# A change to a kernel

A Trainium2 kernel in raw Bass. Each change is traced through the code before it is run; then its result is given, and at the end why.

## The inputs

The reference program's inputs, by name, type and shape:

~~~text
x: float32 [3125, 256]
src: int32 [53125]
dst: int32 [53125]
edge_attr_4: float32 [53125, 4]
edge_weight1: float32 [53125, 1]
L0_gnn_W1l: float32 [256, 256]
L0_gnn_b1l: float32 [256]
L0_gnn_W1r: float32 [256, 256]
L0_gnn_W2l: float32 [256, 256]
L0_gnn_b2l: float32 [256]
L0_gnn_W2r: float32 [256, 256]
L1_gnn_W: float32 [256, 512]
L1_gnn_b: float32 [256]
L2_gnn_mlp_w: float32 [5, 512, 256]
L2_gnn_mlp_b: float32 [5, 256]
L2_gnn_ew1: float32 [5, 1, 128]
L2_gnn_ew2: float32 [5, 3, 128]
L2_gnn_bn_g: float32 [5, 256]
L2_gnn_bn_b: float32 [5, 256]
L3_gnn_W1: float32 [256, 256]
L3_gnn_a1_src: float32 [4, 64]
L3_gnn_a1_dst: float32 [4, 64]
L3_gnn_b1: float32 [256]
L3_gnn_ln_g: float32 [256]
L3_gnn_ln_b: float32 [256]
L3_gnn_W2: float32 [256, 256]
L3_gnn_a2_src: float32 [1, 256]
L3_gnn_a2_dst: float32 [1, 256]
L3_gnn_b2: float32 [256]
~~~

## The kernel

This version passes the check below. Parts that the changes do not touch are left out, as marked.

~~~python
import concourse.bass as bass
from concourse import mybir
from contextlib import ExitStack
FP32 = mybir.dt.float32
BF16 = mybir.dt.bfloat16
I32 = mybir.dt.int32
ALU = mybir.AluOpType
ACT = mybir.ActivationFunctionType
AX = mybir.AxisListType
ds = bass.ds
P = 128
FAR = 1e30
STAGE = 6
class Chain:
    def __init__(self, eng, sem, start=0):
        self.eng, self.sem, self.start, self.n = eng, sem, start, 0
    def step(self, ins):
        ins.then_inc(self.sem, 1)
        self.n += 1
        self.eng.wait_ge(self.sem, self.start + self.n)
def gnn_stack(nc, x, src, dst, edge_attr, edge_w, w0al, b0a, w0ar, w0bl, b0b, w0br, w1, b1,
              mlp_w, mlp_b, ew1, ew2, bn_g, bn_b, gw1, ga1s, ga1d, gb1, ln_g, ln_b, gw2, ga2s, ga2d, gb2,
              out, recs, tab256, tab257, tab260):
    N, F = x.shape
    E = src.shape[0]
    NB = -(-N // P)
    TAIL = N - (NB - 1) * P
    EP = 125
    EC = E // EP
    assert EP * EC == E
    GE = 2 * P
    NG = (E + NB * (GE - 1)) // GE
    NG = -(-NG // 8) * 8
    LOOPS = 625
    LB = -(-LOOPS // P)
    L = mlp_w.shape[0]
    FH = F // 2
    HEADS, HD = ga1s.shape
    LN_EPS = 1e-5
    W260 = F + 4
    ctx = ExitStack()
    with ctx:
        def sb(name, shape, dt=FP32):
            return ctx.enter_context(nc.sbuf_tensor(name, shape, dt))
        sems = {}
        def sem(name):
            if name not in sems:
                sems[name] = ctx.enter_context(nc.semaphore(name))
            return sems[name]
        X = sb("X", [P, NB, F])
        H = sb("H", [P, NB, F])
        ACC = sb("ACC", [P, NB, W260])
        G = sb("G", [P, 8, 2, W260])
        UB = sb("UB", [P, 3328])
        OH = sb("OH", [P, 8, P])
        OHW = sb("OHW", [P, 4, P])
        ATT = sb("ATT", [P, 2, 2, 4])
        ident = sb("ident", [P, P])
        identb = sb("identb", [P, P], BF16)
# ... lines 60 to 63 left out
        REC = sb("REC", [P, NG, 2, 8])
        DREL = sb("DREL", [P, NG * 2])
        SRC = sb("SRC", [P, NG * 2 + 16], I32)
        SLOT = sb("SLOT", [P, 8, 2], I32)
        BROW = sb("BROW", [P, NG + 1], I32)
        OFF = sb("OFF", [P, NG], I32)
# ... lines 70 to 74 left out
        VB = sb("VB", [P, 11, F])
        VL = sb("VL", [P, L, 3, F])
        EWT = sb("EWT", [P, 2, L, 4])
        EW2 = sb("EW2", [4, L, F])
        TT = sb("TT", [P, 2, 4, P])
        LO = sb("LO", [P, L])
# ... lines 81 to 83 left out
        ED = sb("ED", [P, NB, HEADS * 3])
        SAME = sb("SAME", [P, NG])
        gs = sb("gs", [P, 256])
        psT = ctx.enter_context(nc.psum_tensor("psT", [P, 2, 512], FP32))
        psE = ctx.enter_context(nc.psum_tensor("psE", [P, 2, 512], FP32))
        psO = ctx.enter_context(nc.psum_tensor("psO", [P, 2, 512], FP32))
        psL = ctx.enter_context(nc.psum_tensor("psL", [P, 512], FP32))
        psX = ctx.enter_context(nc.psum_tensor("psX", [P, 512], FP32))
        AF = ACC[:, :, 0:F]
# ... lines 93 to 95 left out
        def stat(k, n=NB):
            return st[:, k, 0:n]
        def per_node(k):
            return stat(k).unsqueeze(2).broadcast_to([P, NB, F])
        def gate(eng, name, semaphore, value):
            eng.wait_ge(semaphore, value)
            eng.sem_inc(sem(f"passed_{name}"), 1)
        def settle(eng, name, l):
            if not isinstance(l, int):
                eng.sem_inc(sem(f"passed_{name}"), 1)
        block = ctx.enter_context(nc.Block())
        def at(conv_ng, l, i):
            return i if isinstance(l, int) and l == 0 else l * conv_ng + i
        rings = {"c0": 0, "c1": NG // 8, "c2": 2 * (NG // 8), "c3": 3 * (NG // 8),
                 "g1": (3 + L) * (NG // 8), "g2": (4 + L) * (NG // 8)}
        def arrived(name, ring):
            return (ring + rings[name] + 1) * 32
        def gather(pool, name, table, width, ng, l=0):
            settle(pool, "pool", l)
            with pool.Fori(0, ng // 8) as it:
                for s in range(8):
                    n = at(ng, l, it * 8 + s)
                    if name in ("g1", "g2"):
                        gate(pool, "pool", sem(name + "_msg_done"), n + 1)
                    gate(pool, "pool", sem("idx_ready"), n + rings[name] * 8 + 1)
                    for c in range(2):
                        pool.indirect_dma_start(G[:, s, c, 0:width], None, table[:, :],
                                                bass.IndirectOffsetOnAxis(ap=SLOT[:, s, c:c + 1], axis=0))\
                            .then_inc(sem(f"gathered{s}"), 16)
        def sum_dve(dve, name, width, ng, bias, l=0, weighted=False, cut=None):
            w = 260 if weighted else width
            start = 1 if isinstance(l, int) and l == 0 else l * (ng + 1) + 1
            def add_up(b, par, n_agg, n_acc):
                dve.wait_ge(sem(name + "_agg_done"), n_agg + 8)
                dve.wait_ge(sem(name + "_acc_done"), n_acc)
                acc = ACC[:, ds(b, 1), 0:w].rearrange("p a f -> p (a f)")
                nc.vector.tensor_tensor(acc, acc, psO[:, par, 0:w], ALU.add).then_inc(sem(name + "_acc_done"), 1)
            def ring(it, block=None):
                for s in range(8):
                    k = it * 8 + s
# ... lines 136 to 138 left out
                    if weighted:
                        dve.wait_ge(sem(f"gathered{s}"), arrived(name, it))
                        for c in range(2):
                            nc.vector.tensor_scalar(
# ... lines 143 to 150 left out
                    last.then_inc(sem(name + "_oh_ready"), 1)
# ... lines 152 to 170 left out
                    pe.wait_ge(sem(name + "_oh_ready"), n + 1)
# ... lines 172 to 192 left out
        IN = OH[:, 4:8, :].rearrange("p k f -> p (k f)").rearrange("p (a f) -> p a f", a=2)
        roots = {"c0": 0, "c1": NB, "c2": 2 * NB, "c3": 3 * NB}
        def root_transpose(pe, name, t, l):
            gate(pe, "pe", sem("root_staged"), at(NB, l, t) + roots[name] + 1)
            for k in range(2):
                last = nc.tensor.transpose(psT[:, 0, k * P:(k + 1) * P], IN[:, 0, k * P:(k + 1) * P], ident[:, :])
            last.then_inc(sem("root_tr_done"), 1)
        def root_product(pe, name, t, weights, l, layered):
            n = at(NB, l, t) + roots[name]
            pe.wait_ge(sem("root_copied"), n + 1)
            pe.wait_ge(sem("root_rows_done"), n + 1)
            for k in range(2):
                last = nc.tensor.matmul(psE[:, 0, 0:F], TT[:, 0, k, :], weights(k),
                                        start=(k == 0), stop=(k == 1 and not layered))
            if layered:
                last = nc.tensor.matmul(psE[:, 0, 0:F], OHW[0:4, 2, :],
                                        EW2[:, ds(l, 1), :].rearrange("p a f -> p (a f)"), start=False, stop=True)
            last.then_inc(sem("root_mm_done"), 1)
        def root_rows(dve, name, bias, t, l):
            dve.wait_ge(sem("root_mm_done"), at(NB, l, t) + roots[name] + 1)
            nc.vector.tensor_tensor(H[:, ds(t, 1), :].rearrange("p a f -> p (a f)"), psE[:, 0, 0:F], bias, ALU.add)\
                .then_inc(sem("root_rows_done"), 1)
        def root_act(act, name, hin, l=0, layered=False, loads=None):
            settle(act, "act", l)
            with act.Fori(0, NB) as t:
# ... lines 218 to 228 left out
        denses = {"d0": 0, "d1": NB, "d2": 2 * NB, "e": 3 * NB,
                  "f": (3 + L) * NB, "h": (4 + L) * NB}
        def dense_pool(pool, name, rows, l=0):
            def body(t, par):
                gate(pool, "pool", sem("dense_tr_done"), at(NB, l, t) + denses[name] + 1)
                pool.tensor_copy(IN[:, par, :], rows[:, ds(t, 1), 0:F].rearrange("p a f -> p (a f)"))\
                    .then_inc(sem("dense_staged"), 1)
            settle(pool, "pool", l)
            blocks_two(pool, body)
        def dense_pe(pe, name, weights, l=0, column_sums=False):
            def tr(t, par):
                n = at(NB, l, t) + denses[name]
                pe.wait_ge(sem("dense_copied"), n + 1)
                gate(pe, "pe", sem("dense_staged"), n + 1)
                for k in range(2):
                    last = nc.tensor.transpose(psT[:, par, k * P:(k + 1) * P],
                                               IN[:, par, k * P:(k + 1) * P], ident[:, :])
                last.then_inc(sem("dense_tr_done"), 1)
            def mm(t, par):
                n = at(NB, l, t) + denses[name]
                pe.wait_ge(sem("dense_copied"), n + 3)
                pe.wait_ge(sem("dense_rows_done"), n + 1)
                for k in range(2):
                    last = nc.tensor.matmul(psO[:, par, 0:F], TT[:, par, k, :], weights(k),
                                            start=(k == 0), stop=(k == 1))
                last.then_inc(sem("dense_mm_done"), 1)
            def col(t, first=False, end=False):
                if column_sums:
                    gate(pe, "pe", sem(name + "_relu"), at(NB, l, t) + 1)
                    nc.tensor.matmul(psL[:, 0:F], (lastmask if end else ones)[:, :],
                                     ACC[:, ds(t, 1), 0:F].rearrange("p a f -> p (a f)"), start=first, stop=end)\
                        .then_inc(sem(name + "_col_done"), 1)
# ... lines 261 to 276 left out
            col(NB - 1, end=True)
        def blocks_two(eng, body):
            with eng.Fori(0, NB // 2) as it:
                body(it * 2, 0)
                body(it * 2 + 1, 1)
            body(NB - 1, 0)
        def dense_act(act, name, l=0):
            def body(t, par):
                n = at(NB, l, t) + denses[name]
                act.wait_ge(sem("dense_tr_done"), n + 3)
                gate(act, "act", sem("dense_mm_done"), n + 1)
                nc.scalar.copy(TT[:, par, 0:2, :].rearrange("p k f -> p (k f)"), psT[:, par, 0:2 * P])\
                    .then_inc(sem("dense_copied"), 1)
            settle(act, "act", l)
            blocks_two(act, body)
        def dense_dve(dve, name, scale, l=0, relu=False):
            def body(t, par):
                n = at(NB, l, t) + denses[name]
                dve.wait_ge(sem("dense_mm_done"), n + 3)
                rows = ACC[:, ds(t, 1), 0:F].rearrange("p a f -> p (a f)")
                if scale is None:
                    nc.vector.tensor_scalar(rows, psO[:, par, 0:F], 1.0, None, ALU.mult)\
                        .then_inc(sem("dense_rows_done"), 1)
                else:
                    nc.vector.scalar_tensor_tensor(rows, psO[:, par, 0:F], st[:, scale, ds(t, 1)],
                                                   H[:, ds(t, 1), :].rearrange("p a f -> p (a f)"),
                                                   ALU.mult, ALU.add).then_inc(sem("dense_rows_done"), 1)
                if relu:
                    dve.wait_ge(sem("dense_rows_done"), n + 3)
                    nc.vector.tensor_scalar(rows, rows, 0.0, None, ALU.max).then_inc(sem(name + "_relu"), 1)
            settle(dve, "dve", l)
            blocks_two(dve, body)
        def rsqrt(dve, ch, var, root, res, ready, rooted, value):
            dve.sem_inc(ready, 1)
            dve.wait_ge(rooted, value)
            ch.step(nc.vector.reciprocal(stat(T0), stat(root)))
            ch.step(nc.vector.tensor_tensor(stat(T1), stat(T0), stat(var), ALU.mult))
            ch.step(nc.vector.tensor_tensor(stat(T0), stat(T1), stat(root), ALU.add))
            ch.step(nc.vector.tensor_scalar(stat(T1), stat(T0), 0.5, None, ALU.mult))
            ch.step(nc.vector.reciprocal(stat(res), stat(T1)))
        def sqrt_act(act, name, value, loop=False):
            if loop:
                gate(act, "act", sem(name + "_var"), value)
            else:
                act.wait_ge(sem(name + "_var"), value)
            nc.scalar.activation(stat(SQ), stat(VAR), ACT.Sqrt).then_inc(sem(name + "_root"), 1)
        def layernorm(dve, ch, name, rows, work):
            ch.step(nc.vector.tensor_reduce(stat(SSUM), rows, AX.X, ALU.add))
            ch.step(nc.vector.tensor_scalar(stat(MEAN), stat(SSUM), 1.0 / F, None, ALU.mult))
            ch.step(nc.vector.tensor_tensor(rows, rows, per_node(MEAN), ALU.subtract))
            ch.step(nc.vector.tensor_tensor(work, rows, rows, ALU.mult))
            ch.step(nc.vector.tensor_reduce(stat(SSUM), work, AX.X, ALU.add))
            ch.step(nc.vector.tensor_scalar(stat(VAR), stat(SSUM), 1.0 / F, LN_EPS, ALU.mult, ALU.add))
            rsqrt(dve, ch, VAR, SQ, RS, sem(name + "_var"), sem(name + "_root"), 1)
            ch.step(nc.vector.tensor_tensor(rows, rows, per_node(RS), ALU.mult))
        def l2norm(dve, ch, name, rows, work):
            ch.step(nc.vector.tensor_tensor(work, rows, rows, ALU.mult))
            ch.step(nc.vector.tensor_reduce(stat(SSUM), work, AX.X, ALU.add))
            ch.step(nc.vector.tensor_scalar(stat(VAR), stat(SSUM), 1e-24, None, ALU.max))
            rsqrt(dve, ch, VAR, SQ, RS, sem(name + "_var"), sem(name + "_root"), 1)
            ch.step(nc.vector.tensor_tensor(rows, rows, per_node(RS), ALU.mult))
        OHS = [OH, W0B[:, :, :].rearrange("p k f -> p (k f)").rearrange("p (k f) -> p k f", k=8)]
        HALVES = NG // 4
        spare = WL2[:, :, :, :].rearrange("p l k f -> p (l k f)")
        SELF = spare[:, 0:LB * W260].rearrange("p (t f) -> p t f", t=LB)
        CUR = W1S[:, :, :].rearrange("p k f -> p (k f)")[:, 0:2 * W260].rearrange("p (a f) -> p a f", a=2)
        def gat_views(heads, d):
            w = heads * (d + 1)
            v = {"w": w}
            v["oht"] = UB[:, 0:1024].rearrange("p (k f) -> p k f", k=8)
            v["pen"] = UB[:, 1024:1536].bitcast(BF16).rearrange("p (k f) -> p k f", k=8)
            v["msg"] = spare[:, LB * W260:(LB + 8) * W260].rearrange("p (a c f) -> p a c f", a=4, c=2)
            at_ = 0
            def small(*shape):
                nonlocal at_
                size = 1
                for x in shape:
                    size *= x
                flat = gs[:, at_:at_ + size]
                at_ += size
                if len(shape) == 2:
                    return flat.rearrange("p (a b) -> p a b", a=shape[0])
                return flat.rearrange("p (a b c) -> p a b c", a=shape[0], b=shape[1])
            v["group_max"] = small(heads, 4)
            v["run_max"] = small(2, heads, 4)
            v["lk"] = small(9, 2 * heads)
            v["tmp"] = small(heads, 4)
            v["sc_in"] = small(4, heads)
            v["scale"] = small(4, heads)
            v["z"] = small(8, heads)
            v["wt"] = small(8, heads)
            assert at_ <= 256
            return v
        def gat_dve(dve, name, heads, d):
            V = gat_views(heads, d)
            w, msg, lk, z, wt, scale, tmp = V["w"], V["msg"], V["lk"], V["z"], V["wt"], V["scale"], V["tmp"]
            H1, H2 = heads, 2 * heads
            KS = 5
            K = KS + 4
            def onehots(half, v):
                nc.vector.tensor_tensor(OHS[v][:, :, :], iota[:, :].unsqueeze(1).broadcast_to([P, 8, P]),
                                        DREL[:, ds(half * 8, 8)].unsqueeze(2).broadcast_to([P, 8, P]),
                                        ALU.is_equal).then_inc(sem(name + "_oh_ready"), 1)
            def shifts(ch, half, v):
                same = SAME[:, ds(half * 4, 4)]
                for u in range(4):
                    dve.wait_ge(sem(name + "_scores"), half * 4 + u + 1)
                    nc.vector.tensor_reduce(
                        V["group_max"][:, :, u:u + 1],
                        (psE, psT)[u % 2][:, :, 0:heads * P].rearrange("p c (h f) -> p h c f", h=heads),
                        AX.XY, ALU.max).then_inc(sem(name + "_max_taken"), 1)
                dve.wait_ge(sem(name + "_max_taken"), half * 4 + 6)
                for h in range(heads):
                    last = nc.vector.tensor_tensor_scan(
                        V["run_max"][:, v, h, :], same, V["group_max"][:, h, :],
                        V["run_max"][:, 1 - v, h, 3:4], ALU.add, ALU.max)
                ch.step(last)
                dve.wait_ge(sem(name + "_ed_copied"), half * 4 + 4)
                new = lk[:, 1 + 4 * v:5 + 4 * v, :].rearrange("p u h -> p h u")
                old = lk[:, 4 * v:4 + 4 * v, H1:H2]
                ch.step(nc.vector.tensor_tensor(tmp, V["run_max"][:, v, :, :], new[:, 0:H1, :], ALU.add))
                nc.vector.scalar_tensor_tensor(new[:, H1:H2, :], tmp, 0.2, tmp, ALU.mult, ALU.max)\
                    .then_inc(sem(name + "_lk_ready"), 1)
                dve.wait_ge(sem(name + "_lk_ready"), half + 1)
                ch.step(nc.vector.tensor_tensor(V["sc_in"], old, lk[:, 1 + 4 * v:5 + 4 * v, H1:H2], ALU.subtract))
                ch.step(nc.vector.scalar_tensor_tensor(
                    V["sc_in"], V["sc_in"], 0.0, same.unsqueeze(2).broadcast_to([P, 4, heads]), ALU.min, ALU.add))
                ch.step(nc.vector.tensor_scalar(lk[:, 0, H1:H2], lk[:, 8 if v else 0, H1:H2], 1.0, None, ALU.mult))
            def body(half, v, more=True, further=True):
                ch = Chain(dve, sem(name + "_chain"), half * K + KS)
                rows = G[:, 4 * v:4 * v + 4, :, 0:w].rearrange("p u c (h e) -> p (u c) h e", h=heads)
                score = rows[:, :, :, d:d + 1].rearrange("p k h e -> p k (h e)")
                pl = psL[:, 0:8 * H2].rearrange("p (k h) -> p k h", k=8)
                dve.wait_ge(sem(name + "_looked"), half + 1)
                ch.step(nc.vector.tensor_tensor(z, score, pl[:, :, 0:H1], ALU.add))
                nc.vector.tensor_scalar(score, z, 0.0, 1.0, ALU.mult, ALU.add)
                ch.step(nc.vector.scalar_tensor_tensor(z, z, 0.2, z, ALU.mult, ALU.max))
                ch.step(nc.vector.tensor_tensor(z, z, pl[:, :, H1:H2], ALU.subtract))
                ch.step(nc.vector.tensor_scalar(z, z, 0.0, None, ALU.min))
                nc.vector.sem_inc(sem(name + "_z_ready"), 1)
                dve.wait_ge(sem(name + "_exp_done"), half * 2 + 2)
                for u in range(4):
                    nc.vector.tensor_tensor(
                        msg[:, u, :, 0:w].rearrange("p c (h e) -> p (c h) e", h=heads),
                        G[:, 4 * v + u, :, 0:w].rearrange("p c (h e) -> p (c h) e", h=heads),
                        wt[:, 2 * u:2 * u + 2, :].rearrange("p k h -> p (k h)").unsqueeze(2)
                        .broadcast_to([P, 2 * heads, d + 1]), ALU.mult).then_inc(sem(name + "_msg_done"), 1)
                nc.vector.tensor_scalar(SLOT[:, 4 * v:4 * v + 4, :].rearrange("p s c -> p (s c)"),
                                        SRC[:, ds(half * 8 + 16, 8)], 0, None, ALU.add)\
                    .then_inc(sem("idx_ready"), 4)
                def add_up(u):
                    k = half * 4 + u
                    dve.wait_ge(sem(name + "_cur_ready"), k + 2)
                    dve.wait_ge(sem(name + "_agg_done"), k + 1)
                    dve.wait_ge(sem(name + "_cur_stored"), k + 1)
                    for h in range(heads):
                        part = slice(h * (d + 1), (h + 1) * (d + 1))
                        last = nc.vector.scalar_tensor_tensor(CUR[:, u % 2, part], CUR[:, 1 - u % 2, part],
                                                              scale[:, u, h:h + 1], psO[:, u % 2, part],
                                                              ALU.mult, ALU.add)
                    last.then_inc(sem(name + "_cur_ready"), 1)
                add_up(0)
                add_up(1)
                if more:
                    shifts(ch, half + 1, 1 - v)
                    assert ch.n == K, ch.n
                add_up(2)
                add_up(3)
                if more and further:
                    onehots(half + 2, v)
            onehots(0, 0)
            onehots(1, 1)
            shifts(Chain(dve, sem(name + "_chain")), 0, 0)
            with dve.Fori(0, HALVES // 2 - 1) as it:
                body(it * 2, 0)
                body(it * 2 + 1, 1)
            body(HALVES - 2, 0, further=False)
            body(HALVES - 1, 1, more=False)
            dve.wait_ge(sem(name + "_cur_stored"), NG + 2)
        def gat_pe(pe, name, heads, d):
            V = gat_views(heads, d)
            w, oht, pen, msg, lk = V["w"], V["oht"], V["pen"], V["msg"], V["lk"]
            def transposes(half, v):
                gate(pe, "pe", sem(name + "_oh_ready"), half + 1)
                for q in range(2):
                    gate(pe, "pe", sem(name + "_pen_ready"), half * 4 + q * 2 + 2)
                    for k in range(4):
                        last = nc.tensor.transpose(psX[:, k * P:(k + 1) * P], OHS[v][:, 4 * q + k, :], ident[:, :])
                    last.then_inc(sem(name + "_oht_done"), 1)
            def scores(half, v, ring, groups=range(4)):
                pe.wait_ge(sem(name + "_pen_ready"), half * 4 + 6)
                for u in groups:
                    s = 4 * v + u
                    pe.wait_ge(sem(f"gathered{s}"), arrived(name, ring))
                    gate(pe, "pe", sem(name + "_max_taken"), half * 4 + u + 1)
                    for c in range(2):
                        ps = (psE, psT)[u % 2]
                        nc.tensor.matmul(ps[:, c, 0:heads * P].rearrange("p (h f) -> p h f", h=heads), identb[:, :],
                                         pen[:, 2 * u + c, :].unsqueeze(1).broadcast_to([P, heads, P]),
                                         start=True, stop=False, skip_group_check=True)
                        for h in range(heads):
                            col = h * (d + 1) + d
                            last = nc.tensor.matmul(ps[:, c, h * P:(h + 1) * P],
                                                    G[:, s, c, col:col + 1].broadcast_to([P, P]), ident[:, :],
                                                    start=False, stop=True, is_transpose=True,
                                                    skip_group_check=True)
                    last.then_inc(sem(name + "_scores"), 1)
            def lookups(half, v):
                pe.wait_ge(sem(name + "_lk_ready"), half + 1)
                for k in range(8):
                    last = nc.tensor.matmul(psL[:, k * 2 * heads:(k + 1) * 2 * heads], oht[:, k, :],
                                            lk[:, 1 + 4 * v + k // 2, :], start=True, stop=True)
                last.then_inc(sem(name + "_looked"), 1)
            def sums(half, v, groups):
                for u in groups:
                    pe.wait_ge(sem(name + "_cur_ready"), half * 4 + u + 1)
                    pe.wait_ge(sem(name + "_msg_done"), half * 4 + u + 9)
                    for c in range(2):
                        last = nc.tensor.matmul(psO[:, u % 2, 0:w], OHS[v][:, 2 * u + c, :], msg[:, u, c, 0:w],
                                                start=(c == 0), stop=(c == 1))
                    last.then_inc(sem(name + "_agg_done"), 1)
            def body(half, v, ring):
                transposes(half + 1, 1 - v)
                sums(half, v, (0, 1))
                scores(half + 1, 1 - v, ring + v, (0, 1))
                sums(half, v, (2, 3))
                scores(half + 1, 1 - v, ring + v, (2, 3))
                lookups(half + 1, 1 - v)
            transposes(0, 0)
            scores(0, 0, 0)
            lookups(0, 0)
            with pe.Fori(0, HALVES // 2 - 1) as it:
                body(it * 2, 0, it)
                body(it * 2 + 1, 1, it)
            body(HALVES - 2, 0, HALVES // 2 - 1)
            sums(HALVES - 1, 1, range(4))
        def gat_act(act, name, heads, d):
            V = gat_views(heads, d)
            w, oht, pen, lk = V["w"], V["oht"], V["pen"], V["lk"]
            H1, H2 = heads, 2 * heads
            def masks(half):
                for q in range(2):
                    gate(act, "act", sem(name + "_oht_done"), half * 2 + q + 1)
                    cols = slice(q * 4 * P, (q + 1) * 4 * P)
                    nc.scalar.activation(pen[:, :, :].rearrange("p k f -> p (k f)")[:, cols], psX[:, :], ACT.Copy,
                                         scale=FAR, bias=-FAR).then_inc(sem(name + "_pen_ready"), 1)
                    nc.scalar.copy(oht[:, :, :].rearrange("p k f -> p (k f)")[:, cols], psX[:, :])\
                        .then_inc(sem(name + "_pen_ready"), 1)
            def destinations(half, v):
                for u in range(4):
                    b = act.value_load(BROW[0:1, ds(half * 4 + u + 1, 1)], min_val=0, max_val=NB - 1)
                    nc.scalar.copy(lk[:, 1 + 4 * v + u, 0:H1], ED[:, ds(b, 1), 0:H1].rearrange("p a h -> p (a h)"))\
                        .then_inc(sem(name + "_ed_copied"), 1)
            def weights(half):
                gate(act, "act", sem(name + "_z_ready"), half + 1)
                nc.scalar.activation(V["wt"].rearrange("p k h -> p (k h)"), V["z"].rearrange("p k h -> p (k h)"),
                                     ACT.Exp).then_inc(sem(name + "_exp_done"), 1)
                nc.scalar.activation(V["scale"].rearrange("p k h -> p (k h)"),
                                     V["sc_in"].rearrange("p k h -> p (k h)"), ACT.Exp)\
                    .then_inc(sem(name + "_exp_done"), 1)
            def store(half, v):
                for u in range(4):
                    b = act.value_load(BROW[0:1, ds(half * 4 + u + 1, 1)], min_val=0, max_val=NB - 1)
                    act.wait_ge(sem(name + "_cur_stored"), half * 4 + u + 2)
                    gate(act, "act", sem(name + "_cur_ready"), half * 4 + u + 3)
                    nc.scalar.copy(ED[:, ds(b, 1), H1:H2].rearrange("p a h -> p (a h)"), lk[:, 1 + 4 * v + u, H1:H2])
                    nc.scalar.copy(ACC[:, ds(b, 1), 0:w].rearrange("p a f -> p (a f)"), CUR[:, u % 2, 0:w])\
                        .then_inc(sem(name + "_cur_stored"), 1)
            def body(half, v):
                weights(half)
                masks(half + 1)
                destinations(half + 1, 1 - v)
                store(half, v)
            act.wait_ge(sem(name + "_scored"), 1)
            masks(0)
            destinations(0, 0)
            with act.Fori(0, HALVES // 2 - 1) as it:
                body(it * 2, 0)
                body(it * 2 + 1, 1)
            body(HALVES - 2, 0)
            weights(HALVES - 1)
            store(HALVES - 1, 1)
            act.wait_ge(sem(name + "_self_in"), 1)
            n = LB * heads
            nc.scalar.activation(gs[:, 200:200 + n], gs[:, 120:120 + n], ACT.Exp).then_inc(sem(name + "_self_exp"), 1)
            nc.scalar.activation(gs[:, 160:160 + n], gs[:, 80:80 + n], ACT.Exp).then_inc(sem(name + "_self_exp"), 1)
        def store_table(sp, table, rows, ready, value, done):
            sp.wait_ge(sem(ready), value)
            sp.dma_start(table.rearrange("(t p) f -> p t f", p=P), rows).then_inc(sem(done), 16)
        def load_records(eng, half, r):
            loaded = sem(f"recs_grouped{half}")
            for u in range(4):
                g = r * 8 + half * 4 + u
                off = eng.value_load(OFF[0:1, ds(g, 1)], min_val=0, max_val=E)
                eng.dma_start(REC[:, ds(g, 1), :, :].rearrange("p g c k -> p (g c k)"),
                              recs[ds(off, GE), :].rearrange("(p c) k -> p (c k)", p=P)).then_inc(loaded, 16)
            gate(eng, f"load{half}", loaded, r * 64 + 64)
        AHEAD = NG // 8 - NB
        rec = H[:, 0:NB, :].rearrange("p t f -> p (t f)")[0:EP, 0:EC * 8].rearrange("p (c k) -> p c k", k=8)
# ... lines 576 to 583 left out
        def _(sp):
# ... lines 585 to 594 left out
            sp.dma_start(recs[0:E, :].rearrange("(p c) k -> p (c k)", p=EP), rec.rearrange("p c k -> p (c k)"))\
              .then_inc(sem("recs_stored"), 16)
            sp.dma_start(recs[E:E + GE, :].rearrange("(p c) k -> p (c k)", p=P), tail).then_inc(sem("recs_stored"), 16)
            sp.wait_ge(sem("recs_stored"), 32)
            sp.wait_ge(sem("groups_cut"), 1)
# ... lines 600 to 625 left out
        def _(act):
# ... lines 627 to 646 left out
            for k in range(6):
                act.wait_ge(sem("wt_done"), k + 1)
                W = (W0A, W0B, W1S)[k // 2]
                nc.scalar.copy(W[:, 2 * (k % 2):2 * (k % 2) + 2, :].rearrange("p k f -> p (k f)"), psT[:, k % 2, :])\
                    .then_inc(sem("wt_copied"), 1)
            for l in range(L):
                act.wait_ge(sem("ew2_done"), l + 1)
                nc.scalar.copy(EW2[:, l, :], psL[0:4, 0:F]).then_inc(sem("ew2_copied"), 1)
            act.wait_ge(sem("recs_stored"), 32)
            act.wait_ge(sem("groups_cut"), 1)
# ... lines 657 to 676 left out
            if STAGE >= 4:
                for t in range(NB):
                    act.wait_ge(sem("s4_done"), t + 1)
                    nc.scalar.copy(UB[0:4, t * P:(t + 1) * P], psL[0:4, 0:P]).then_inc(sem("s4_copied"), 1)
                act.wait_ge(sem("s4_copied"), NB + 1)
                act.wait_ge(sem("t2_ready"), 1)
# ... lines 683 to 748 left out
        def _(pe):
# ... lines 750 to 786 left out
            if STAGE >= 4:
                pe.wait_ge(sem("s4_ready"), 1)
                for t in range(NB):
                    pe.wait_ge(sem("s4_copied"), t + 1)
                    nc.tensor.transpose(psL[0:4, 0:P], ED[:, t, 0:4], ident[:, :]).then_inc(sem("s4_done"), 1)
                with pe.Fori(0, L) as l:
                    def layer_weights(first):
                        return lambda k: WL2[:, ds(l, 1), first + k, :].rearrange("p a f -> p (a f)")
                    sum_pe(pe, "c3", F, NG, layer_weights(0), l, layered=True)
# ... lines 796 to 812 left out
        def _(dve):
# ... lines 814 to 878 left out
            def cut(r):
                for half in range(2):
                    dve.wait_ge(sem(f"recs_grouped{half}"), r * 64 + 64)
                nc.vector.tensor_tensor(DREL[:, ds(r * 16, 16)].rearrange("p (g c) -> p g c", c=2),
                                        REC[:, ds(r * 8, 8), :, 1],
                                        bi[:, ds(r * 8, 8)].unsqueeze(2).broadcast_to([P, 8, 2]), ALU.subtract)
                nc.vector.tensor_scalar(SRC[:, ds(r * 16, 16)].rearrange("p (g c) -> p g c", c=2),
                                        REC[:, ds(r * 8, 8), :, 0].bitcast(I32), 0, None, ALU.add)\
                    .then_inc(sem("ring_cut"), 1)
                dve.wait_ge(sem("ring_cut"), r + 1)
# ... lines 889 to 895 left out
            dve.sem_inc(sem("s4_copied"), 1)
            dve.sem_inc(sem("e_sq_used"), 2)
            for name in ["g1", "g2"]:
                dve.sem_inc(sem(name + "_max_taken"), 2)
                dve.sem_inc(sem(name + "_cur_ready"), 2)
                dve.sem_inc(sem(name + "_pen_ready"), 2)
                dve.sem_inc(sem(name + "_cur_stored"), 2)
            def clear_sums():
                nc.vector.memset(ACC[:, :, :], 0.0)
                ch.step(nc.vector.memset(psO[:, :, :], 0.0))
# ... lines 906 to 948 left out
            if STAGE >= 4:
# ... lines 950 to 952 left out
                with dve.Fori(0, L) as l:
                    KE = 20
# ... lines 955 to 996 left out
            def scores(name, heads, d, a_src, a_dst, tab):
                HW = H[:, :, :]
                for vec, where in ((a_dst, ED[:, :, 0:heads]), (a_src, None)):
                    ch.step(nc.vector.tensor_tensor(HW, AF, VB[:, vec, :].unsqueeze(1).broadcast_to([P, NB, F]),
                                                    ALU.mult))
                    dest = where if where is not None else gs[:, 0:NB * heads].rearrange("p (t h) -> p t h", h=heads)
                    ch.step(nc.vector.tensor_reduce(dest, HW.rearrange("p t (h d) -> p t h d", h=heads), AX.X, ALU.add))
                if heads > 1:
                    ch.step(nc.vector.tensor_copy(HW, AF))
                    for h in range(heads):
                        nc.vector.tensor_copy(ACC[:, :, h * (d + 1):h * (d + 1) + d], H[:, :, h * d:(h + 1) * d])
                for h in range(heads):
                    last = nc.vector.tensor_copy(
                        ACC[:, :, h * (d + 1) + d:(h + 1) * (d + 1)],
                        gs[:, 0:NB * heads].rearrange("p (t h) -> p t h", h=heads)[:, :, h:h + 1])
                ch.step(last)
                dve.sem_inc(sem(tab + "_ready"), 1)
                w = heads * (d + 1)
                own = SELF[:, :, 0:w].rearrange("p t (h e) -> p t h e", h=heads)
                nc.vector.tensor_copy(ED[:, 0:LB, 2 * heads:3 * heads],
                                      gs[:, 0:LB * heads].rearrange("p (t h) -> p t h", h=heads))
                ch.step(nc.vector.tensor_copy(SELF[:, :, 0:w], ACC[:, 0:LB, 0:w]))
                for h in range(heads):
                    nc.vector.memset(own[:, :, h, d:d + 1], 1.0)
                nc.vector.memset(ED[:, :, heads:2 * heads], -0.2 * FAR)
                dve.wait_ge(sem(tab + "_stored"), 16)
                V = gat_views(heads, d)
                nc.vector.memset(CUR[:, :, :], 0.0)
                nc.vector.memset(V["run_max"][:, :, :, :], -FAR)
                nc.vector.memset(V["lk"], 0.0)
                clear_sums()
                dve.sem_inc(sem(name + "_scored"), 1)
# ... lines 1029 to 1051 left out
            def normalise(heads, d):
                den = gs[:, 0:NB * heads].rearrange("p (t h) -> p t h", h=heads)
                acc = ACC[:, :, 0:heads * (d + 1)].rearrange("p t (h e) -> p t h e", h=heads)
                for h in range(heads):
                    last = nc.vector.tensor_scalar(den[:, :, h:h + 1], acc[:, :, h, d:d + 1], 1e-30, None, ALU.max)
                ch.step(last)
                ch.step(nc.vector.reciprocal(gs[:, 0:NB * heads], gs[:, 0:NB * heads]))
                for h in range(heads):
                    last = nc.vector.tensor_tensor(H[:, :, h * d:(h + 1) * d], acc[:, :, h, 0:d],
                                                   den[:, :, h:h + 1].broadcast_to([P, NB, d]), ALU.mult)
                ch.step(last)
            def each_row(vec):
                return VB[:, vec, :].unsqueeze(1).broadcast_to([P, NB, F])
# ... lines 1065 to 1092 left out
_INS = ['x', 'src', 'dst', 'edge_attr_4', 'edge_weight1', 'L0_gnn_W1l', 'L0_gnn_b1l', 'L0_gnn_W1r', 'L0_gnn_W2l',
# ... lines 1094 to 1096 left out
def kernel(**inputs):
# ... lines 1098 to 1103 left out
    for name in _INS:
        a = _np.ascontiguousarray(inputs[name])
        arrays[f"in_{name}_dram"] = a
        args.append(nc.dram_tensor(f"in_{name}_dram", a.shape, _mybir.dt.from_np(a.dtype), kind="ExternalInput").ap())
# ... lines 1108 to 1110 left out
    args.append(nc.dram_tensor("out_0_dram", (n, f), fp32, kind="ExternalOutput").ap())
    rows = -(-n // 128) * 128
    args.append(nc.dram_tensor("edge_records", (e + 256, 8), fp32).ap())
    for width in (f, f + 1, f + 4):
        args.append(nc.dram_tensor(f"source_rows_{width}", (rows, width), fp32).ap())
# ... lines 1116 to 1119 left out
~~~

## The check

Each version is built for the chip and then run in the instruction-level simulator with its race detector on. The run must end, and the outputs must be finite and agree with the reference within bounds. A version can fail by a data race, a semaphore race, a deadlock, NaN or inf, wrong values, a read of memory that it has not written, or a refusal by the build. The simulator fills memory that was never written with NaN and refuses most reads of bytes that still belong to an earlier tile.

## Change 1, to the kernel above

~~~diff
--- before.py
+++ after.py
@@ -344,7 +344,17 @@
             w = heads * (d + 1)
             v = {"w": w}
             v["oht"] = UB[:, 0:1024].rearrange("p (k f) -> p k f", k=8)
-            v["pen"] = UB[:, 1024:1536].bitcast(BF16).rearrange("p (k f) -> p k f", k=8)
+            v["ohb"] = UB[:, 1024:1536].bitcast(BF16).rearrange("p (k f) -> p k f", k=8)
+            rows = 8 * heads
+            v["rel"] = UB[:, 1536:1536 + 2 * rows].rearrange("p (a k h) -> p a k h", a=2, h=heads)
+            v["ends"] = UB[:, 1600:1600 + 2 * rows].rearrange("p (a k h) -> p a k h", a=2, h=heads)
+            v["absent"] = UB[:, 1664:1664 + rows].rearrange("p (k h) -> p k h", h=heads)
+            v["chunk_max"] = UB[:, 1696:1696 + rows].rearrange("p (k h) -> p k h", h=heads)
+            v["same_edge"] = UB[0:rows, 1728:1728 + P + 1]
+            v["keep"] = UB[0:rows, 1860:1860 + P]
+            v["row"] = UB[0:rows, 1988:1988 + 2 * P].rearrange("r (a f) -> r a f", a=2)
+            v["warm"] = UB[:, 2244:2246]
+            v["rel_row"] = UB[0:rows, 2248:2248 + P]
             v["msg"] = spare[:, LB * W260:(LB + 8) * W260].rearrange("p (a c f) -> p a c f", a=4, c=2)
             at_ = 0
             def small(*shape):
@@ -371,21 +381,34 @@
             V = gat_views(heads, d)
             w, msg, lk, z, wt, scale, tmp = V["w"], V["msg"], V["lk"], V["z"], V["wt"], V["scale"], V["tmp"]
             H1, H2 = heads, 2 * heads
-            KS = 5
+            KS = 9
             K = KS + 4
+            rows_n = 8 * heads
             def onehots(half, v):
+                rel = DREL[:, ds(half * 8, 8)].unsqueeze(2)
+                nc.vector.tensor_scalar(V["rel"][:, v, :, :], rel.broadcast_to([P, 8, heads]), 1.0, None, ALU.mult)
                 nc.vector.tensor_tensor(OHS[v][:, :, :], iota[:, :].unsqueeze(1).broadcast_to([P, 8, P]),
-                                        DREL[:, ds(half * 8, 8)].unsqueeze(2).broadcast_to([P, 8, P]),
-                                        ALU.is_equal).then_inc(sem(name + "_oh_ready"), 1)
+                                        rel.broadcast_to([P, 8, P]), ALU.is_equal).then_inc(sem(name + "_oh_ready"), 1)
+            def neighbours(half):
+                dve.wait_ge(sem(name + "_rel_copied"), half + 1)
+                nc.vector.tensor_tensor(V["same_edge"][:, 1:P], V["rel_row"][:, 1:P], V["rel_row"][:, 0:P - 1],
+                                        ALU.is_equal)\
+                    .then_inc(sem(name + "_same_ready"), 1)
+            def segments(ch, half):
+                dve.wait_ge(sem(name + "_keep_ready"), half * 2 + 2)
+                dve.wait_ge(sem(name + "_score_rows"), half + 1)
+                ch.step(nc.vector.tensor_tensor_scan(V["row"][:, 0, :], V["keep"], psT[0:rows_n, 1, 0:P], -FAR,
+                                                     ALU.add, ALU.max))
+                nc.vector.tensor_tensor(V["row"][:, 0, :], V["row"][:, 0, :], V["row"][:, 1, :], ALU.mult)\
+                    .then_inc(sem(name + "_ends_ready"), 1)
             def shifts(ch, half, v):
                 same = SAME[:, ds(half * 4, 4)]
-                for u in range(4):
-                    dve.wait_ge(sem(name + "_scores"), half * 4 + u + 1)
-                    nc.vector.tensor_reduce(
-                        V["group_max"][:, :, u:u + 1],
-                        (psE, psT)[u % 2][:, :, 0:heads * P].rearrange("p c (h f) -> p h c f", h=heads),
-                        AX.XY, ALU.max).then_inc(sem(name + "_max_taken"), 1)
-                dve.wait_ge(sem(name + "_max_taken"), half * 4 + 6)
+                dve.wait_ge(sem(name + "_selected"), half + 1)
+                sel = psE[:, 1, 0:2 * rows_n].rearrange("p (k a h) -> p k a h", k=8, a=2)
+                ch.step(nc.vector.tensor_scalar(V["absent"], sel[:, :, 1, :], FAR, -FAR, ALU.mult, ALU.add))
+                ch.step(nc.vector.tensor_tensor(V["chunk_max"], V["absent"], sel[:, :, 0, :], ALU.add))
+                pairs = V["chunk_max"].rearrange("p (u c) h -> p h u c", c=2)
+                ch.step(nc.vector.tensor_tensor(V["group_max"], pairs[:, :, :, 0], pairs[:, :, :, 1], ALU.max))
                 for h in range(heads):
                     last = nc.vector.tensor_tensor_scan(
                         V["run_max"][:, v, h, :], same, V["group_max"][:, h, :],
@@ -414,8 +437,12 @@
                 ch.step(nc.vector.tensor_tensor(z, z, pl[:, :, H1:H2], ALU.subtract))
                 ch.step(nc.vector.tensor_scalar(z, z, 0.0, None, ALU.min))
                 nc.vector.sem_inc(sem(name + "_z_ready"), 1)
+                if more:
+                    neighbours(half + 1)
                 dve.wait_ge(sem(name + "_exp_done"), half * 2 + 2)
                 for u in range(4):
+                    if u == 2 and more:
+                        segments(ch, half + 1)
                     nc.vector.tensor_tensor(
                         msg[:, u, :, 0:w].rearrange("p c (h e) -> p (c h) e", h=heads),
                         G[:, 4 * v + u, :, 0:w].rearrange("p c (h e) -> p (c h) e", h=heads),
@@ -446,7 +473,11 @@
                     onehots(half + 2, v)
             onehots(0, 0)
             onehots(1, 1)
-            shifts(Chain(dve, sem(name + "_chain")), 0, 0)
+            first = Chain(dve, sem(name + "_chain"))
+            neighbours(0)
+            segments(first, 0)
+            shifts(first, 0, 0)
+            assert first.n == KS, first.n
             with dve.Fori(0, HALVES // 2 - 1) as it:
                 body(it * 2, 0)
                 body(it * 2 + 1, 1)
@@ -455,33 +486,38 @@
             dve.wait_ge(sem(name + "_cur_stored"), NG + 2)
         def gat_pe(pe, name, heads, d):
             V = gat_views(heads, d)
-            w, oht, pen, msg, lk = V["w"], V["oht"], V["pen"], V["msg"], V["lk"]
-            def transposes(half, v):
+            w, oht, ohb, msg, lk = V["w"], V["oht"], V["ohb"], V["msg"], V["lk"]
+            rows_n = 8 * heads
+            psXb = psX[:, :].bitcast(BF16)
+            def relatives(half, v):
                 gate(pe, "pe", sem(name + "_oh_ready"), half + 1)
-                for q in range(2):
-                    gate(pe, "pe", sem(name + "_pen_ready"), half * 4 + q * 2 + 2)
-                    for k in range(4):
-                        last = nc.tensor.transpose(psX[:, k * P:(k + 1) * P], OHS[v][:, 4 * q + k, :], ident[:, :])
-                    last.then_inc(sem(name + "_oht_done"), 1)
-            def scores(half, v, ring, groups=range(4)):
-                pe.wait_ge(sem(name + "_pen_ready"), half * 4 + 6)
-                for u in groups:
-                    s = 4 * v + u
-                    pe.wait_ge(sem(f"gathered{s}"), arrived(name, ring))
-                    gate(pe, "pe", sem(name + "_max_taken"), half * 4 + u + 1)
-                    for c in range(2):
-                        ps = (psE, psT)[u % 2]
-                        nc.tensor.matmul(ps[:, c, 0:heads * P].rearrange("p (h f) -> p h f", h=heads), identb[:, :],
-                                         pen[:, 2 * u + c, :].unsqueeze(1).broadcast_to([P, heads, P]),
-                                         start=True, stop=False, skip_group_check=True)
-                        for h in range(heads):
-                            col = h * (d + 1) + d
-                            last = nc.tensor.matmul(ps[:, c, h * P:(h + 1) * P],
-                                                    G[:, s, c, col:col + 1].broadcast_to([P, P]), ident[:, :],
-                                                    start=False, stop=True, is_transpose=True,
-                                                    skip_group_check=True)
-                    last.then_inc(sem(name + "_scores"), 1)
+                nc.tensor.transpose(psT[0:rows_n, 0, 0:P], V["rel"][:, v, :, :].rearrange("p k h -> p (k h)"),
+                                    ident[:, :]).then_inc(sem(name + "_rel_done"), 1)
+            def transposes(half):
+                gate(pe, "pe", sem(name + "_ohb_ready"), half + 1)
+                for k in range(8):
+                    last = nc.tensor.transpose(psXb[:, k * P:(k + 1) * P], ohb[:, k, :], identb[:, :])
+                last.then_inc(sem(name + "_oht_done"), 1)
+            def score_rows(half, v, ring):
+                for u in range(4):
+                    pe.wait_ge(sem(f"gathered{4 * v + u}"), arrived(name, ring))
+                pe.sem_inc(sem("passed_pe"), 1)
+                col = G[:, 4 * v:4 * v + 4, :, 0:w].rearrange("p u c (h e) -> p (u c) h e", h=heads)[:, :, :, d]
+                nc.tensor.transpose(psT[0:rows_n, 1, 0:P], col, ident[:, :]).then_inc(sem(name + "_score_rows"), 1)
+            def ends(half):
+                gate(pe, "pe", sem(name + "_ends_ready"), half + 1)
+                for a in range(2):
+                    last = nc.tensor.transpose(psE[:, 0, a * rows_n:(a + 1) * rows_n], V["row"][:, a, :],
+                                               ident[0:rows_n, 0:rows_n])
+                last.then_inc(sem(name + "_ends_done"), 1)
+            def select(half, v):
+                gate(pe, "pe", sem(name + "_ends_copied"), half + 1)
+                for k in range(8):
+                    last = nc.tensor.matmul(psE[:, 1, k * 2 * heads:(k + 1) * 2 * heads], OHS[v][:, k, :],
+                                            V["ends"][:, :, k, :], start=True, stop=True)
+                last.then_inc(sem(name + "_selected"), 1)
             def lookups(half, v):
+                pe.wait_ge(sem(name + "_oht_ready"), half + 1)
                 pe.wait_ge(sem(name + "_lk_ready"), half + 1)
                 for k in range(8):
                     last = nc.tensor.matmul(psL[:, k * 2 * heads:(k + 1) * 2 * heads], oht[:, k, :],
@@ -496,14 +532,20 @@
                                                 start=(c == 0), stop=(c == 1))
                     last.then_inc(sem(name + "_agg_done"), 1)
             def body(half, v, ring):
-                transposes(half + 1, 1 - v)
-                sums(half, v, (0, 1))
-                scores(half + 1, 1 - v, ring + v, (0, 1))
+                relatives(half + 1, 1 - v)
+                transposes(half + 1)
+                sums(half, v, (0,))
+                score_rows(half + 1, 1 - v, ring + v)
+                sums(half, v, (1,))
+                ends(half + 1)
+                select(half + 1, 1 - v)
                 sums(half, v, (2, 3))
-                scores(half + 1, 1 - v, ring + v, (2, 3))
                 lookups(half + 1, 1 - v)
-            transposes(0, 0)
-            scores(0, 0, 0)
+            relatives(0, 0)
+            transposes(0)
+            score_rows(0, 0, 0)
+            ends(0)
+            select(0, 0)
             lookups(0, 0)
             with pe.Fori(0, HALVES // 2 - 1) as it:
                 body(it * 2, 0, it)
@@ -512,16 +554,29 @@
             sums(HALVES - 1, 1, range(4))
         def gat_act(act, name, heads, d):
             V = gat_views(heads, d)
-            w, oht, pen, lk = V["w"], V["oht"], V["pen"], V["lk"]
+            w, oht, ohb, lk = V["w"], V["oht"], V["ohb"], V["lk"]
             H1, H2 = heads, 2 * heads
+            def narrow(half, v):
+                gate(act, "act", sem(name + "_oh_ready"), half + 1)
+                nc.scalar.copy(ohb[:, :, :].rearrange("p k f -> p (k f)"), OHS[v][:, :, :].rearrange("p k f -> p (k f)"))\
+                    .then_inc(sem(name + "_ohb_ready"), 1)
+            def relatives(half):
+                gate(act, "act", sem(name + "_rel_done"), half + 1)
+                nc.scalar.copy(V["rel_row"], psT[0:8 * heads, 0, 0:P]).then_inc(sem(name + "_rel_copied"), 1)
             def masks(half):
-                for q in range(2):
-                    gate(act, "act", sem(name + "_oht_done"), half * 2 + q + 1)
-                    cols = slice(q * 4 * P, (q + 1) * 4 * P)
-                    nc.scalar.activation(pen[:, :, :].rearrange("p k f -> p (k f)")[:, cols], psX[:, :], ACT.Copy,
-                                         scale=FAR, bias=-FAR).then_inc(sem(name + "_pen_ready"), 1)
-                    nc.scalar.copy(oht[:, :, :].rearrange("p k f -> p (k f)")[:, cols], psX[:, :])\
-                        .then_inc(sem(name + "_pen_ready"), 1)
+                gate(act, "act", sem(name + "_same_ready"), half + 1)
+                nc.scalar.activation(V["keep"], V["same_edge"][:, 0:P], ACT.Copy, scale=FAR, bias=-FAR)\
+                    .then_inc(sem(name + "_keep_ready"), 1)
+                nc.scalar.activation(V["row"][:, 1, :], V["same_edge"][:, 1:P + 1], ACT.Copy, scale=-1.0, bias=1.0)\
+                    .then_inc(sem(name + "_keep_ready"), 1)
+            def widen(half):
+                gate(act, "act", sem(name + "_oht_done"), half + 1)
+                nc.scalar.copy(oht[:, :, :].rearrange("p k f -> p (k f)"), psX[:, :].bitcast(BF16))\
+                    .then_inc(sem(name + "_oht_ready"), 1)
+            def ends(half):
+                gate(act, "act", sem(name + "_ends_done"), half + 1)
+                nc.scalar.copy(V["ends"].rearrange("p a k h -> p (a k h)"), psE[:, 0, 0:16 * heads])\
+                    .then_inc(sem(name + "_ends_copied"), 1)
             def destinations(half, v):
                 for u in range(4):
                     b = act.value_load(BROW[0:1, ds(half * 4 + u + 1, 1)], min_val=0, max_val=NB - 1)
@@ -543,14 +598,23 @@
                     nc.scalar.copy(ACC[:, ds(b, 1), 0:w].rearrange("p a f -> p (a f)"), CUR[:, u % 2, 0:w])\
                         .then_inc(sem(name + "_cur_stored"), 1)
             def body(half, v):
+                narrow(half + 1, 1 - v)
+                relatives(half + 1)
                 weights(half)
                 masks(half + 1)
+                widen(half + 1)
                 destinations(half + 1, 1 - v)
+                ends(half + 1)
                 store(half, v)
             act.wait_ge(sem(name + "_scored"), 1)
+            narrow(0, 0)
+            relatives(0)
             masks(0)
+            widen(0)
             destinations(0, 0)
+            ends(0)
             with act.Fori(0, HALVES // 2 - 1) as it:
+                nc.scalar.activation(V["warm"][:, 0:1], V["warm"][:, 1:2], ACT.Exp)
                 body(it * 2, 0)
                 body(it * 2 + 1, 1)
             body(HALVES - 2, 0)
@@ -568,8 +632,8 @@
             for u in range(4):
                 g = r * 8 + half * 4 + u
                 off = eng.value_load(OFF[0:1, ds(g, 1)], min_val=0, max_val=E)
-                eng.dma_start(REC[:, ds(g, 1), :, :].rearrange("p g c k -> p (g c k)"),
-                              recs[ds(off, GE), :].rearrange("(p c) k -> p (c k)", p=P)).then_inc(loaded, 16)
+                eng.dma_start(REC[:, ds(g, 1), :, :].rearrange("p g c k -> p (g c) k"),
+                              recs[ds(off, GE), :].rearrange("(c p) k -> p c k", p=P)).then_inc(loaded, 16)
             gate(eng, f"load{half}", loaded, r * 64 + 64)
         AHEAD = NG // 8 - NB
         rec = H[:, 0:NB, :].rearrange("p t f -> p (t f)")[0:EP, 0:EC * 8].rearrange("p (c k) -> p c k", k=8)
@@ -896,9 +960,7 @@
             dve.sem_inc(sem("s4_copied"), 1)
             dve.sem_inc(sem("e_sq_used"), 2)
             for name in ["g1", "g2"]:
-                dve.sem_inc(sem(name + "_max_taken"), 2)
                 dve.sem_inc(sem(name + "_cur_ready"), 2)
-                dve.sem_inc(sem(name + "_pen_ready"), 2)
                 dve.sem_inc(sem(name + "_cur_stored"), 2)
             def clear_sums():
                 nc.vector.memset(ACC[:, :, :], 0.0)
@@ -1022,6 +1084,7 @@
                 dve.wait_ge(sem(tab + "_stored"), 16)
                 V = gat_views(heads, d)
                 nc.vector.memset(CUR[:, :, :], 0.0)
+                nc.vector.memset(UB[:, 1536:2304], 0.0)
                 nc.vector.memset(V["run_max"][:, :, :, :], -FAR)
                 nc.vector.memset(V["lk"], 0.0)
                 clear_sums()
~~~

### Trace

1. Hunks in order.
 - gat_views: `pen` goes. `ohb` takes UB 1024:1536. `rel`, `ends`, `absent`, `chunk_max`, `same_edge`, `keep`, `row`, `warm`, `rel_row` take UB 1536:2376.
 - gat_dve: KS 5 to 9; `rel` written; `neighbours` and `segments` new; `shifts` reads psE bank 1.
 - gat_dve body and prologue: calls placed, one Chain `first`.
 - gat_pe: `relatives` (psT bank 0), `transposes` (psX as bf16), `score_rows` (psT bank 1), `ends` (psE bank 0), `select` (psE bank 1).
 - gat_act: `narrow`, `relatives`, `masks`, `widen`, `ends`, a warm Exp.
 - load_records: edge layout `(p c)` becomes `(c p)`.
 - Seeds of `_max_taken` and `_pen_ready` removed; memset of UB 1536:2304 added.

2. Layout. Do the UB views overlap? W260 = F+4 and F is 256, so heads 4 gives w=260 and rows=32. rel 1536–1600, ends 1600–1664, absent 1664–1696, chunk_max 1696–1728, same_edge 1728–1857, keep 1860–1988, row 1988–2244, warm 2244–2246, rel_row 2248–2376. They are disjoint and below 3328. With heads 1 no piece is larger. The 1024 bf16 of `ohb` fill 512 fp32 words exactly.

3. First reads. The memset stops at 2304 while rel_row runs to 2376. Is the rest unwritten? `nc.scalar.copy(V["rel_row"], psT[0:8 * heads, 0, 0:P])` writes all 128 columns, and `neighbours` waits `_rel_copied`. Columns 0 and 128 of same_edge are only ever the memset's zero, as intended: `neighbours` writes 1:P. warm column 1 is memset too, and ACT waits `_scored` before any use.

4. Arithmetic. keep = FAR·same − FAR is 0 inside a run and −FAR at its start. The scan gives max(state+keep, score), a running maximum per run. row 1 = 1 − same_edge[e+1] marks run ends, the last column always 1. The product keeps the maximum at an end. `select` contracts edges against the one-hot, so a destination with one run per chunk gets its maximum and 1; one without gets 0 and 0. absent = FAR·present − FAR is then 0 or −FAR, and adding the maximum is right.

5. Does each destination form one run? The new load puts edge off + 128c + p at partition p, so a chunk holds consecutive edges. Records are written in their input order and groups cut by offsets, so destinations arrive grouped at least by block. Order inside a block is an input property that no printed line states. The `(c p)` change only makes sense with sorted destinations. Other consumers shown read REC by [p, g, c, k], and src, dst and attributes travel together, so sums are only permuted. Edges past the block match no one-hot; their ends have finite values and zero weight.

6. Chain count. `segments` has 1 step. `shifts` has absent, chunk_max, group_max, scan, tmp, two sc_in, lk 0: 8. Sum 9 = KS. Body adds 4, so K=13. The prologue reaches 9 and body(0) starts at 9; body(1) starts at 22 = 9+13. The last body starts at its own multiple and only uses 4. The asserts agree.

7. Prologue for deadlock. DVE onehots(0), onehots(1), then waits rel_copied ≥ 1. ACT narrow(0) needs oh_ready 1; PE relatives(0) gives rel_done 1; ACT copies. DVE same_ready 1, ACT masks give keep_ready 2. PE transposes need ohb_ready 1, then score_rows 1 after the gathers (8 seeded slots). DVE ends_ready 1; ACT has passed widen (oht_done 1) and destinations and waits ends_done; PE ends, ACT ends_copied, PE select, DVE shifts. No cycle.

8. A middle trip, half h. PE runs relatives(h+1) and transposes(h+1), then sums u=0, which needs only msg u=0. DVE emits msg 0 and 1 before `if u == 2 and more: segments`, so PE reaches score_rows and sums u=1 needs nothing from segments. cur_ready is 4h+2 by then, meeting 4h+1 and 4h+2. The gather for h+1 needs msg_done ≤ 4h+8, already reached with the 8 seeds. ACT performs ends(h+1) before store(h): does DVE need a store first? add_up(0), (1) need cur_stored 4h+1, 4h+2, covered by seeds and earlier stores. shifts follows select, which follows ACT ends. add_up(2) needs 4h+3, which store u=0 gives after add_up(0). Closed. The last trips: body(HALVES−2) uses onehots(HALVES−1), made in body(HALVES−3); the final body has more=False and no new waits.

9. Reuse of buffers.
 - psT bank 0: the next PE relatives follows ends, reached through same_ready and rel_copied, so the ACT copy is over.
 - psT bank 1: PE ends waited ends_ready, after the scan.
 - psE bank 0: PE select waited ends_copied.
 - psE bank 1: the next select follows ends_ready from a DVE segments after the earlier shifts and its chain waits.
 - psX: PE lookups wait oht_ready before the next transposes.
 - oht, ohb: ACT waits oht_done, which PE raises after the previous lookups; the Trainium skill's TensorE page says matmuls start and complete in program order.
 - rel_row: ACT masks waited same_ready. same_edge: DVE segments waited keep_ready 2h+2. keep: same_ready comes after the previous scan. row 1: ACT waited ends_done. row 0: DVE waited selected. ends: ends_done follows the previous select.
 - OHS[v] and rel[v] are rewritten at onehots(h+2), after agg_done of u=3, behind narrow, select and relatives of h.
 - lk: ACT destinations now follow relatives' gate on rel_done, behind PE lookups(h).

10. G's score column: DVE overwrites it with 1.0 after `_looked`, which PE raises after score_rows and select of that half. Closed. Readers under oh_ready also need the earlier un-incremented `rel` write; the Trainium skill's PSUM page calls the VectorE queue strict FIFO, and its VectorE page has the next op wait for the pipe unless it is not held. The increment sits on the later, far longer instruction.

11. Operands. The bf16 transposes write psX as bf16 with 1024 unit-step even runs, the form in which the PSUM page says elements land at their own address. DVE takes one PSUM input in the scan (keep in SBUF) and one in chunk_max. All start partitions are 0. `col` is a three-dimensional stationary operand of 8×heads, steps 260 and d+1, and `ends[:, :, k, :]` a three-dimensional moving operand against a flat output; element counts match (32 and 8, or 8 and 2). Whether a builder check demands equal ranks is not visible; the Trainium skill does not say.

12. Removed waits. `_max_taken`, `_scores` and `_pen_ready` have no printed user left. Part of self_loops and the dense code is hidden. The UB memset follows earlier PE and ACT work through the dense results and cur_stored; hidden UB users cannot be checked. About nine more semaphores per GAT layer, with the total not formable.

13. No printed line shows a fault. The riskiest new access is row 1, written by ACT masks while PE ends of the previous half may read it; `gate(act, "act", sem(name + "_ends_done"), half + 1)` closes it. Residual risks are the rank of the matmul operands and sortedness of destinations. The forecast is a pass.

Verdict before the run: it passes the check (chance of passing: 73 in 100).

### Result

The version passed the check.

## Why change 1 passed

A near version failed with a data race:

~~~text
PsumBankConflict: PSUM bank conflict (core 0): PE WRITE(psT) and the earlier Activation READ(psT) both use PSUM bank 0, partitions 0-31, and nothing orders them: the earlier instruction is Activation instruction #1095 and engine PE is only synchronized with Activation instructions through #1094.
Prior Instruction I-928 : ACT TensorCopy out=[dt.float32@UB_set+2248:[[3328, 32], [1, 128]]] in=[dt.float32@psT_set+128:[[1024, 32], [1, 128]]]  update:S[g1_rel_copied]++1
[cut]
~~~

From that version to this one (the hunks that bear on the fault; 5 others are left out):

~~~diff
--- before.py
+++ after.py
@@ -398,5 +398,5 @@
                 dve.wait_ge(sem(name + "_keep_ready"), half * 2 + 2)
                 dve.wait_ge(sem(name + "_score_rows"), half + 1)
-                ch.step(nc.vector.tensor_tensor_scan(V["row"][:, 0, :], V["keep"], psT[0:rows_n, 0, 0:P], -FAR,
+                ch.step(nc.vector.tensor_tensor_scan(V["row"][:, 0, :], V["keep"], psT[0:rows_n, 1, 0:P], -FAR,
                                                      ALU.add, ALU.max))
                 nc.vector.tensor_tensor(V["row"][:, 0, :], V["row"][:, 0, :], V["row"][:, 1, :], ALU.mult)\
@@ -492,5 +492,5 @@
             def relatives(half, v):
                 gate(pe, "pe", sem(name + "_oh_ready"), half + 1)
-                nc.tensor.transpose(psT[0:rows_n, 0, P:2 * P], V["rel"][:, v, :, :].rearrange("p k h -> p (k h)"),
+                nc.tensor.transpose(psT[0:rows_n, 0, 0:P], V["rel"][:, v, :, :].rearrange("p k h -> p (k h)"),
                                     ident[:, :]).then_inc(sem(name + "_rel_done"), 1)
             def transposes(half):
@@ -504,5 +504,5 @@
                 pe.sem_inc(sem("passed_pe"), 1)
                 col = G[:, 4 * v:4 * v + 4, :, 0:w].rearrange("p u c (h e) -> p (u c) h e", h=heads)[:, :, :, d]
-                nc.tensor.transpose(psT[0:rows_n, 0, 0:P], col, ident[:, :]).then_inc(sem(name + "_score_rows"), 1)
+                nc.tensor.transpose(psT[0:rows_n, 1, 0:P], col, ident[:, :]).then_inc(sem(name + "_score_rows"), 1)
             def ends(half):
                 gate(pe, "pe", sem(name + "_ends_ready"), half + 1)
@@ -563,5 +563,5 @@
             def relatives(half):
                 gate(act, "act", sem(name + "_rel_done"), half + 1)
-                nc.scalar.copy(V["rel_row"], psT[0:8 * heads, 0, P:2 * P]).then_inc(sem(name + "_rel_copied"), 1)
+                nc.scalar.copy(V["rel_row"], psT[0:8 * heads, 0, 0:P]).then_inc(sem(name + "_rel_copied"), 1)
             def masks(half):
                 gate(act, "act", sem(name + "_same_ready"), half + 1)
~~~

The easiest place to break is psT. `relatives` on PE writes the transposed `rel`, ACT copies it to `rel_row`, and in the prologue PE goes on through `transposes` to `score_rows` with no wait that follows `_rel_copied`. In `body`, the `sums` before `score_rows` waits on `_msg_done`, which DVE raises only after `neighbours` waited for `_rel_copied`. In this version `score_rows` writes `psT[0:rows_n, 1, 0:P]`, another bank from the one ACT reads, so no order is needed. Bank 0 is next written by the following `relatives`. That comes after PE's `ends`, gated on `_ends_ready`, and DVE raises this only after `neighbours` waited for `_rel_copied`.

The near version put both transposes in bank 0: columns 0:P for the scores, P:2*P for `rel`. Its message prints the ACT read at `psT_set+128`, over 32 partitions, updating `g1_rel_copied`. The PE instruction is cut off; it is likely `score_rows`, since the following `relatives` is ordered as above. PE was synchronized with Activation only through #1094, and the read is #1095.

Disjoint columns do not help: by message and by the Trainium skill's PSUM page, a TensorE write and a ScalarE read of one bank and quadrant must be ordered. That page reports such a pair raising `PSUM_COLLISION` on trn2. The near version was not run on a chip.

The trace in hindsight. The forecast was right. Step 9 decided it: bank 0 is protected through `_rel_copied`, bank 1 by the scan's completion before `_ends_ready`. It did not set `score_rows` beside the ACT copy, the pair the near version fails on, though step 1 places them in different banks.

Step 11, "1024 unit-step even runs": there are eight runs of 128 per partition, 1024 elements in all. Step 12, "About nine more semaphores": eleven names are added and three removed, so net eight.

Step 5 left destination order unproved, and step 12 left hidden users of UB. The pass settles the operand ranks in step 11 for the builder, and the order for these inputs only. Step 10's account of the un-incremented `rel` write remains weak for a chip.

To carry over. When a change gives a PSUM tensor a second producer on PE while ACT still reads the first, check banks and quadrants instead of columns. If they share one, find a wait on PE that follows the ACT read.
